# Expert phase: activation transposes moved from the tensor engine to the SP DMA queue, with new hi/lo layouts, semaphore bases and weight-chunk load schedule

A Trainium2 kernel in raw Bass, reviewed for correctness before it was run.

## The reference

~~~python
import numpy as np
import jax
import jax.numpy as jnp
def _softmax(x, axis=-1):
    return jax.nn.softmax(x, axis=axis)
def _gelu(x):
    return jax.nn.gelu(x, approximate=True)
def _silu(x):
    return jax.nn.silu(x)
def _sigmoid(x):
    return jax.nn.sigmoid(x)
def _layernorm(x, axis=-1, eps=1e-05):
    m = jnp.mean(x, axis=axis, keepdims=True)
    v = jnp.var(x, axis=axis, keepdims=True)
    return (x - m) / jnp.sqrt(v + eps)
def _scatter_add(tgt, idx, src, axis=0):
    return tgt.at[idx].add(src)
def _segment_sum(src, seg, n):
    return jax.ops.segment_sum(src, seg, n)
kernel_name = 'mk_xattn_ffn_d1_seqx_r2_03801f'
def setup_inputs(seed: int=0):
    np.random.seed(seed)
    _w = jnp.asarray
    def _rec_inputs():
        import jax
        import jax.numpy as jnp
        _rk = jax.random.key(seed)
        x = 7.22e-05 + 1 * jax.random.normal(jax.random.fold_in(_rk, 1), (4, 1024, 1024), jnp.float32)
        _lenS = 1024 - jax.random.randint(jax.random.fold_in(_rk, 7), (4,), 0, max(1, 1024 // 4) + 1, jnp.int32)
        _lenS2 = 1024 - jax.random.randint(jax.random.fold_in(_rk, 8), (4,), 0, max(1, 1024 // 4) + 1, jnp.int32)
        _ctx_1024P = jax.random.normal(jax.random.fold_in(_rk, 11), (4, 16, 512), jnp.float32)
        _ctx_1024c = jax.random.dirichlet(jax.random.fold_in(_rk, 511), 0.3 * jnp.ones((16,), jnp.float32), (4, 1024))
        _ctx_1024t = jnp.einsum('bsk,bkd->bsd', _ctx_1024c, _ctx_1024P)
        _ctx_1024t = _ctx_1024t * jax.lax.rsqrt(jnp.mean(jnp.square(_ctx_1024t)) + 1e-12) * 0.953939
        ctx_1024 = 2.81802e-05 + 1.00001 * (_ctx_1024t + 0.3 * jax.random.normal(jax.random.fold_in(_rk, 611), (4, 1024, 512), jnp.float32))
        return (x, ctx_1024)
    x, ctx_1024 = _rec_inputs()
    def _L0_xattn_setup():
        import jax, jax.numpy as jnp
        import numpy as np
        key = jax.random.key(seed)
        ks = jax.random.split(key, 6)
        B, L, N, C, D = (8, 256, 1024, 512, 128)
        return {'teacher_logits': jax.random.normal(ks[0], (B, L, N), dtype=jnp.float32), 'teacher_features': jax.random.normal(ks[1], (B, N, C), dtype=jnp.float32), 'Wq': jax.random.normal(ks[2], (D, C), dtype=jnp.float32) * (1.0 / np.sqrt(C)), 'bq': jnp.zeros((D,), dtype=jnp.float32), 'Wk': jax.random.normal(ks[3], (D, C), dtype=jnp.float32) * (1.0 / np.sqrt(C)), 'bk': jnp.zeros((D,), dtype=jnp.float32)}
    _L0_xattn_all = _L0_xattn_setup()
    _L0_xattn_in = {k: v for k, v in _L0_xattn_all.items() if k in ('Wq', 'bq', 'Wk', 'bk')}
    del _L0_xattn_all
    def _L0_ffn_setup():
        import jax, jax.numpy as jnp
        import numpy as np
        SWIGLU_ALPHA = 1.702
        SWIGLU_LIMIT = 7.0
        B, S, H, E, K, I = (2, 1024, 1024, 32, 4, 512)
        key = jax.random.key(seed)
        ks = jax.random.split(key, 8)
        return {'hidden_states': jax.random.normal(ks[0], (B, S, H), jnp.float32), 'gate_w': jax.random.normal(ks[1], (E, H), jnp.float32) * 0.02, 'gate_b': jnp.zeros((E,), jnp.float32), 'w_gate': jax.random.normal(ks[2], (E, H, I), jnp.float32) * 0.02, 'b_gate': jnp.zeros((E, I), jnp.float32), 'w_up': jax.random.normal(ks[3], (E, H, I), jnp.float32) * 0.02, 'b_up': jnp.zeros((E, I), jnp.float32), 'w_down': jax.random.normal(ks[4], (E, I, H), jnp.float32) * 0.02, 'b_down': jnp.zeros((E, H), jnp.float32)}
    _L0_ffn_all = _L0_ffn_setup()
    _L0_ffn_in = {k: v for k, v in _L0_ffn_all.items() if k in ('gate_w', 'gate_b', 'w_gate', 'b_gate', 'w_up', 'b_up', 'w_down', 'b_down')}
    del _L0_ffn_all
    return {'x': x, 'ctx_1024': ctx_1024, 'L0_xattn_Wq': _L0_xattn_in['Wq'], 'L0_xattn_bq': _L0_xattn_in['bq'], 'L0_xattn_Wk': _L0_xattn_in['Wk'], 'L0_xattn_bk': _L0_xattn_in['bk'], 'L0_ffn_gate_w': _L0_ffn_in['gate_w'], 'L0_ffn_gate_b': _L0_ffn_in['gate_b'], 'L0_ffn_w_gate': _L0_ffn_in['w_gate'], 'L0_ffn_b_gate': _L0_ffn_in['b_gate'], 'L0_ffn_w_up': _L0_ffn_in['w_up'], 'L0_ffn_b_up': _L0_ffn_in['b_up'], 'L0_ffn_w_down': _L0_ffn_in['w_down'], 'L0_ffn_b_down': _L0_ffn_in['b_down']}
def reference(x, ctx_1024, L0_xattn_Wq, L0_xattn_bq, L0_xattn_Wk, L0_xattn_bk, L0_ffn_gate_w, L0_ffn_gate_b, L0_ffn_w_gate, L0_ffn_b_gate, L0_ffn_w_up, L0_ffn_b_up, L0_ffn_w_down, L0_ffn_b_down):
    import jax
    import jax.numpy as jnp
    def _L0_xattn_ref(teacher_logits, teacher_features, Wq, bq, Wk, bk):
        import jax, jax.numpy as jnp
        import numpy as np
        query = jnp.einsum('bnc,dc->bnd', teacher_features, Wq) + bq
        key = jnp.einsum('bnc,dc->bnd', teacher_features, Wk) + bk
        energy = jnp.einsum('bnd,bmd->bnm', query, key)
        attention = jax.nn.softmax(energy, axis=-1)
        x_m = jnp.einsum('bln,bmn->blm', teacher_logits, attention)
        return x_m
    def _L0_ffn_ref(hidden_states, gate_w, gate_b, w_gate, b_gate, w_up, b_up, w_down, b_down):
        import jax, jax.numpy as jnp
        import numpy as np
        SWIGLU_ALPHA = 1.702
        SWIGLU_LIMIT = 7.0
        B, S, H, E, K, I = (2, 1024, 1024, 32, 4, 512)
        Bb, Ss, Hh = hidden_states.shape
        x = hidden_states.reshape(-1, Hh)
        logits = x @ gate_w.T + gate_b
        topk_logits, topk_idx = jax.lax.top_k(logits, K)
        topk_weight = jax.nn.softmax(topk_logits.astype(jnp.float32), axis=-1)
        flat_idx = topk_idx.reshape(-1)
        xs = jnp.repeat(x, K, axis=0)
        order = jnp.argsort(flat_idx)
        xt = xs[order]
        gid = flat_idx[order]
        group_sizes = jnp.bincount(flat_idx, length=E).astype(jnp.int32)
        gate = jax.lax.ragged_dot(xt, w_gate, group_sizes) + b_gate[gid]
        up = jax.lax.ragged_dot(xt, w_up, group_sizes) + b_up[gid]
        gate = jnp.minimum(gate, SWIGLU_LIMIT)
        up = jnp.clip(up, -SWIGLU_LIMIT, SWIGLU_LIMIT)
        glu = gate * jax.nn.sigmoid(SWIGLU_ALPHA * gate)
        activated = (up + 1.0) * glu
        outs = jax.lax.ragged_dot(activated, w_down, group_sizes) + b_down[gid]
        inv = jnp.argsort(order)
        outs = outs[inv].reshape(-1, K, Hh)
        y = jnp.sum(outs * topk_weight[..., None], axis=1).astype(x.dtype)
        return y.reshape(Bb, Ss, Hh)
    x = x + _L0_xattn_ref(_layernorm(x, axis=-1), ctx_1024, L0_xattn_Wq, L0_xattn_bq, L0_xattn_Wk, L0_xattn_bk)
    x = x + _L0_ffn_ref(_layernorm(x, axis=-1), L0_ffn_gate_w, L0_ffn_gate_b, L0_ffn_w_gate, L0_ffn_b_gate, L0_ffn_w_up, L0_ffn_b_up, L0_ffn_w_down, L0_ffn_b_down)
    return x
_drawn_inputs = setup_inputs
def setup_inputs(seed=0):
    import zlib
    import numpy as np
    out = dict(_drawn_inputs(seed))
    spreads = {'L0_xattn_bq': (0.0, 0.1),
     'L0_xattn_bk': (0.0, 0.8),
     'L0_ffn_gate_b': (0.0, 0.1),
     'L0_ffn_b_gate': (0.0, 0.572),
     'L0_ffn_b_up': (0.0, 0.8),
     'L0_ffn_b_down': (0.0, 0.1)}
    factors = {}
    for name, (base, spread) in spreads.items():
        noise = np.random.default_rng([zlib.crc32(name.encode()), seed]).standard_normal(out[name].shape)
        drawn = base * np.exp(spread * noise) if base else spread * noise
        out[name] = jnp.asarray(drawn.astype(out[name].dtype))
    for name, factor in factors.items():
        out[name] = (out[name] * factor).astype(out[name].dtype)
    return out
~~~

## The kernel before

This version passed the check below.

Parts that the change does not touch are left out, as marked.

~~~python
from contextlib import ExitStack
import concourse.bass as bass
from concourse import mybir
ALU = mybir.AluOpType
ACT = mybir.ActivationFunctionType
AX_X = mybir.AxisListType.X
F32 = mybir.dt.float32
F16 = mybir.dt.float16
I32 = mybir.dt.int32
U32 = mybir.dt.uint32
P = 128
EPS = 1e-5
ALPHA = 1.702
LIMIT = 7.0
TOPK = 4
LO, HI = 0, 1
PASSES = ((HI, HI), (HI, LO), (LO, HI))
S_ROWS = 256.0
S_PROB = 16384.0
S_W = 256.0
S_ACT = 256.0
CHUNK = 2048
RING = 3
MIN_TILES = 3
class Tally:
# ... lines 26 to 30 left out
    def now(self):
        return self.base + self.n
def alone(eng, sem, value, passed):
    eng.wait_ge(sem, value)
    eng.sem_inc(passed, 1)
# ... lines 36 to 45 left out
def xattn_moe_kernel(nc, x, ctx_in, Wq, bq, Wk, bk, gate_w, gate_b, w_gate, b_gate, w_up, b_up,
                     w_down, b_down, acc):
    B, L, H = x.shape
    C = ctx_in.shape[2]
    D = Wq.shape[0]
    E, _, I = w_gate.shape
    T = B * L
    NT = L // P
    KH, KC, KI = H // P, C // P, I // P
    HALF = 512
    assert L == H == 1024 and D == P and acc.shape[0] == T + P
    SLOTS = E * T
    NCHUNK = 3 * KH * I // CHUNK
    MAXT = 256
# ... lines 60 to 62 left out
    xn_tab = nc.dram_tensor("xn_tab", (T + P, 2 * H), F16, kind="Internal").ap()
    xn_rows = xn_tab.rearrange("(n p) h -> n p h", p=P)
    slots = nc.dram_tensor("slots", (SLOTS + 2 * P, 4), I32, kind="Internal").ap()
    with ExitStack() as whole:
        ident = whole.enter_context(nc.sbuf_tensor("ident", [P, P], F32))
        tile_start = whole.enter_context(nc.sbuf_tensor("tile_start", [1, 64], I32))
        slot_row = whole.enter_context(nc.sbuf_tensor("slot_row", [1, MAXT], I32))
        W = whole.enter_context(nc.sbuf_tensor("W", [P, 2, 2, NCHUNK * CHUNK], F16))
        stage = whole.enter_context(nc.sbuf_tensor("stage", [P, RING, CHUNK], F32))
        s_stage = [whole.enter_context(nc.semaphore(f"chunk_in{r}")) for r in range(RING)]
        s_whi = whole.enter_context(nc.semaphore("weights_hi"))
        s_wlo = whole.enter_context(nc.semaphore("weights_lo"))
# ... lines 75 to 82 left out
        def cut_hi(act, e, par, c):
            act.wait_ge(s_stage[c % RING], 32 * e + 16 * (c // RING) + 16)
            act.activation(W[:, par, HI, c * CHUNK:(c + 1) * CHUNK], stage[:, c % RING, :], ACT.Copy, scale=S_W).then_inc(s_whi, 1)
        def cut_lo(dve, e, par, c):
            dve.wait_ge(s_whi, NCHUNK * e + c + 1)
            dve.scalar_tensor_tensor(out=W[:, par, LO, c * CHUNK:(c + 1) * CHUNK], in0=stage[:, c % RING, :], scalar=S_W,
                                     in1=W[:, par, HI, c * CHUNK:(c + 1) * CHUNK], op0=ALU.mult, op1=ALU.subtract).then_inc(s_wlo, 1)
        attention_and_routing(nc, locals())
        experts(nc, locals())
def attention_and_routing(nc, g):
    B, L, H, C, D, E, T = g["B"], g["L"], g["H"], g["C"], g["D"], g["E"], g["T"]
    NT, KH, KC, HALF, SLOTS, MAXT = g["NT"], g["KH"], g["KC"], g["HALF"], g["SLOTS"], g["MAXT"]
# ... lines 95 to 98 left out
    with ExitStack() as ctx:
        def sb(name, shape, dt):
            return ctx.enter_context(nc.sbuf_tensor(name, shape, dt))
        def psum(name, shape, dt):
            return ctx.enter_context(nc.psum_tensor(name, shape, dt))
        def sem(name):
            return ctx.enter_context(nc.semaphore(name))
        xr = sb("xr", [P, 2, H], F32)
        XT = sb("XT", [P, KH, L, 2], F16)
# ... lines 108 to 115 left out
        WT = sb("WT", [P, 2, KC, D], F32)
# ... lines 117 to 157 left out
        AT = W_flat[:, :, 0:2 * KH * L].rearrange("p a (c k l) -> p a c k l", c=2, k=KH)
# ... lines 159 to 198 left out
        s_sc = sem("prob_scale_ready")
        s_ahi = sem("prob_hi")
        s_alo = sem("prob_lo")
        s_AT = sem("prob_transposed")
        s_ATev = sem("probT_evacuated")
# ... lines 204 to 233 left out
        CTX_STEPS = range(2, 2 + NT // 2)
# ... lines 235 to 270 left out
        def _(sp):
            for t in range(2):
                sp.sem_inc(s_xnout[t], 16)
            def load_x(dst, sems, b, t):
                sp.dma_start(dst[:, t % 2, :], x_rows[at(nc, b, B - 1), t].rearrange("o p h -> (o p) h")).then_inc(sems[t % 2], 16)
# ... lines 276 to 293 left out
            zero = x2T[:, :, :].rearrange("p k q -> p (k q)")
            sp.dma_start(xn_rows[T // P], zero.bitcast(F16)).then_inc(s_padout, 16)
            sp.dma_start(acc_rows[T // P], zero).then_inc(s_padout, 16)
            for t in range(2):
# ... lines 298 to 301 left out
            def step(s, b1, b2, more):
                if b1 is None and s == 2:
                    for done in (s_xs, s_alo, s_xlo, s_E):
                        sp.wait_ge(done, B * NT)
                    for c in range(RING):
                        g["load_chunk"](sp, 0, c)
                def next_x1():
                    alone(sp, s_xs, tile(b1, s + 1), s_past)
                    if s < NT - 2:
                        load_x(x1, s_x1, batch(b1), s + 2)
                    else:
                        load_x(x1, s_x1, batch(following(b1)), s + 2 - NT)
                def next_ctx():
                    alone(sp, s_cT, per(NT // 2, b1, NT), s_past)
                    load_ctx(batch(b1) + 2)
                if b1 is not None:
# ... lines 318 to 320 left out
                if b2 is not None and s < NT:
                    n = tile(b2, s)
                    sp.wait_ge(s_x2, tile(b2, s + 1))
                    sp.dma_start(acc_rows[bass.ds(n, 1)].rearrange("o p h -> (o p) h"), xr[:, s % 2, :]).then_inc(s_x2out[s % 2], 16)
                    sp.wait_ge(s_lo2, tile(b2, s + 1))
                    sp.dma_start(xn_rows[bass.ds(n, 1)].rearrange("o p h -> (o p) h"),
                                 x2h[:, s % 2].rearrange("p h a -> p (h a)")).then_inc(s_xnout[s % 2], 16)
                    if s < NT - 2 or b1 is not None:
                        alone(sp, s_x2out[s % 2], per(8 * NT, b2, 16 * (s // 2 + 1)), s_past)
                        load_x(xr, s_xr, batch(b2 if s < NT - 2 else following(b2)), (s + 2) % NT)
                    if b1 is None:
                        sp.wait_ge(s_wlo, s - 1)
                        g["load_chunk"](sp, 0, s - 2 + RING)
            schedule(sp, step, prepare)
            for t in range(2):
                sp.wait_ge(s_x2out[t], 16 * B * NT // 2)
            for t in range(2):
                sp.wait_ge(s_xnout[t], 16 * (B * NT // 2 + 1))
        @block.gpsimd
        def _(pool):
            pool.memset(ident[:], 0.0).then_inc(s_const, 1)
            pool.memset(ones[:], 1.0).then_inc(s_const, 1)
            pool.memset(before[:], 1.0).then_inc(s_const, 1)
            pool.memset(upto[:], 1.0).then_inc(s_const, 1)
            pool.memset(seen[:], 0.0).then_inc(s_const, 1)
            pool.wait_ge(s_const, 5)
            pool.affine_select(out=ident[:], in_=ident[:], compare_op=ALU.not_equal, fill=1.0, base=0,
                               pattern=[[-1, P]], channel_multiplier=1).then_inc(s_const, 1)
            pool.affine_select(out=before[:], in_=before[:], compare_op=ALU.is_gt, fill=0.0, base=0,
# ... lines 350 to 366 left out
            def step(s, b1, b2, more):
                if b2 is not None and first(b2) and s == 1:
                    pool.wait_ge(s_padout, 16 * 5)
                if b1 is not None:
                    guarded(pool, more if s < 2 else None, lambda: inverse_root(0, tile(b1, s + 1)))
                done = lagged(b2, s, 2)
                if done:
                    bt, n = done
                    alone(pool, s_pack, tile(bt, n + 1), s_past)
                    for k in range(TOPK):
                        pool.indirect_dma_start(
                            out=slots[:, :], out_offset=bass.IndirectOffsetOnAxis(dest[:, n % 2, k:k + 1], 0),
                            in_=pack[:, n % 2, k, :], in_offset=None).then_inc(s_slotout[n % 2], 16)
                if b2 is not None and s < NT:
                    inverse_root(1, tile(b2, s + 1))
            schedule(pool, step, lambda: None)
            for t in range(2):
                pool.wait_ge(s_slotout[t], 16 * TOPK * (B * NT // 2))
        @block.scalar
        def _(act):
            for n in range(2 * KC + KH):
                act.wait_ge(s_wT, n + 1)
                if n < 2 * KC:
                    act.activation(WT[:, n // KC, n % KC, :], psT[:, n % 2 * HALF:n % 2 * HALF + D], ACT.Copy).then_inc(s_wTev, 1)
                else:
                    act.activation(gateT[:, n - 2 * KC, :], psT[:, n % 2 * HALF:n % 2 * HALF + E], ACT.Copy).then_inc(s_wTev, 1)
            def context(bk, pair):
                act.wait_ge(s_cT, per(NT // 2, bk, pair + 1))
                act.activation(cxT[:, :, pair * 2 * P:(pair + 1) * 2 * P].rearrange("p c (t q) -> p t c q", t=2),
                               psT[:, :].rearrange("p (t c q) -> p t c q", t=2, c=KC), ACT.Copy).then_inc(s_cTev, 1)
            def prepare():
                for pair in range(NT // 2):
                    context((0, 0), pair)
                act.wait_ge(s_padout, 16 * 5)
            def step(s, b1, b2, more):
# ... lines 402 to 406 left out
                def attention_out(bk, m):
                    act.wait_ge(s_AT, tile(bk, m + 1))
                    dst = AT[:, par(bk), :, :, m * P:(m + 1) * P].rearrange("p o a k q -> p (o a) k q")
                    act.activation(dst, psT_pairs, ACT.Copy).then_inc(s_ATev, 1)
                def hi_parts():
                    act.wait_ge(s_sc, tile(b1, s + 1))
                    act.activation(ah[:, s % 2, :, HI], prob[:], ACT.Copy, scale=sc[:, 0:1]).then_inc(s_ahi, 1)
                    act.wait_ge(s_xs, tile(b1, s + 1))
                    act.activation(xnh[:, :, HI], xs[:], ACT.Copy, scale=S_ROWS).then_inc(s_xhi, 1)
                def rows_out(s):
                    act.wait_ge(s_xT, tile(b1, s + 1))
                    act.activation(XT_w[:, :, s * P:(s + 1) * P], psT[:, :].rearrange("p (k q) -> p k q", q=P),
                                   ACT.Copy).then_inc(s_xTev, 1)
                if b1 is not None:
                    guarded(act, own, exponent)
                    if s >= 1 and b2 is not None:
                        guarded(act, own, lambda: attention_out(b1, s - 1))
                    elif s >= 1:
                        if s - 1 in CTX_STEPS:
# ... lines 426 to 429 left out
                if late:
                    bt, n = late
                    act.wait_ge(s_xnout[n % 2], per(8 * NT, bt, 16 * (n // 2 + 1)))
                    act.wait_ge(s_xs2, tile(bt, n + 1))
                    act.activation(x2h[:, n % 2, :, HI], xs2[:], ACT.Copy, scale=S_ROWS).then_inc(s_hi2, 1)
                if b1 is not None:
                    guarded(act, own, hi_parts)
                    if s >= 1 and b2 is None:
                        attention_out(b1, s - 1)
                if late:
                    act.wait_ge(s_x2T, tile(bt, n + 1))
                    act.activation(x2T[:], psT[:, :].rearrange("p (k q) -> p k q", q=P), ACT.Copy).then_inc(s_x2Tev, 1)
                if b1 is not None and b2 is not None:
                    if s in CTX_STEPS:
                        guarded(act, more, lambda: context(following(b1), s - CTX_STEPS[0]))
                    guarded(act, own, lambda: rows_out(s))
                elif b1 is not None and s == NT - 1:
                    rows_out(s)
# ... lines 448 to 460 left out
        def _(pe):
            pe.wait_ge(s_const, 8)
            pe.wait_ge(s_small, 16 * 6)
            for n in range(2 * KC + KH):
# ... lines 465 to 467 left out
                if n < 2 * KC:
                    pe.transpose(dst[:, 0:D], wqk_in[:, n // KC, n % KC * P:(n % KC + 1) * P], ident[:]).then_inc(s_wT, 1)
                else:
                    k = n - 2 * KC
                    pe.transpose(dst[:, 0:E], gate_in[:, k * P:(k + 1) * P], ident[0:E, 0:E]).then_inc(s_wT, 1)
            pe.wait_ge(s_wTev, 2 * KC + KH)
            pe.wait_ge(s_ready, 1)
# ... lines 475 to 513 left out
            def step(s, b1, b2, more):
# ... lines 515 to 522 left out
                if b1 is not None and s >= 1:
                    def attention_in():
                        alone(pe, s_xTev, tile(b1, s), s_past)
                        pe.wait_ge(s_alo, tile(b1, s))
                        transpose_words(ah_w[(s - 1) % 2], s_AT)
                    guarded(pe, own, attention_in)
                if b2 is not None and s == 0:
                    alone(pe, s_xTev, tile(b2, NT), s_past)
                    pe.wait_ge(s_alo, tile(b2, NT))
                    transpose_words(ah_w[(NT - 1) % 2], s_AT)
                if b2 is not None and s < NT:
# ... lines 534 to 595 left out
        def _(dve):
# ... lines 597 to 618 left out
            def queries_and_keys(bk):
                for n in range(4):
                    dve.wait_ge(s_qk, per(4, bk, n + 1))
                    dve.tensor_scalar(qk[:, n // 2, n % 2 * HALF:(n % 2 + 1) * HALF], quarter[n],
                                      bqk[:, n // 2:n // 2 + 1], None, ALU.add).then_inc(s_qkev, 1)
            def step(s, b1, b2, more):
# ... lines 625 to 636 left out
                def lo_parts():
                    dve.wait_ge(s_ahi, tile(b1, s + 1))
                    dve.wait_ge(s_sc, tile(b1, s + 1))
                    dve.scalar_tensor_tensor(out=ah[:, s % 2, :, LO], in0=prob[:], scalar=sc[:, 0:1],
                                             in1=ah[:, s % 2, :, HI], op0=ALU.mult, op1=ALU.subtract).then_inc(s_alo, 1)
                    dve.wait_ge(s_xhi, tile(b1, s + 1))
                    dve.scalar_tensor_tensor(out=xnh[:, :, LO], in0=xs[:], scalar=S_ROWS, in1=xnh[:, :, HI],
                                             op0=ALU.mult, op1=ALU.subtract).then_inc(s_xlo, 1)
                if b1 is not None:
                    guarded(dve, own, maximum_and_norm)
                late, latest = lagged(b2, s, 1), lagged(b2, s, 2)
                if late:
                    bt, n = late
                    dve.wait_ge(s_hi2, tile(bt, n + 1))
                    dve.scalar_tensor_tensor(out=x2h[:, n % 2, :, LO], in0=xs2[:], scalar=S_ROWS, in1=x2h[:, n % 2, :, HI],
                                             op0=ALU.mult, op1=ALU.subtract).then_inc(s_lo2, 1)
                if latest:
# ... lines 654 to 658 left out
                    for k in range(TOPK):
                        v.inc(dve.tensor_tensor_reduce(out=junk[:, k, :], in0=oh[:, j, k, :], in1=rk[:], scale=1.0, scalar=0.0,
                                                       op0=ALU.mult, op1=ALU.add, accum_out=dest_f[:, k:k + 1]))
                    alone(dve, v.sem, v.now(), s_past)
                    if n < 2 and not isinstance(bt[0], int):
                        with dve.If(bt[0] > 0):
                            alone(dve, s_slotout[j], per(8 * NT * TOPK, bt, 0), s_past)
                    else:
                        dve.wait_ge(s_slotout[j], per(8 * NT * TOPK, bt, 16 * TOPK * (n // 2)))
# ... lines 668 to 671 left out
                    v.inc(dve.tensor_copy(pack[:, j, :, 1].bitcast(F32), wt[:]))
                    v.inc(dve.tensor_scalar(pack[:, j, :, 2].bitcast(F32), wt[:], 1.0 / (S_ACT * S_W), None, ALU.mult))
                    v.inc(dve.tensor_copy(pack[:, j, :, 0], tok[:].to_broadcast([P, TOPK])))
                    dve.wait_ge(v.sem, v.now())
                    dve.tensor_tensor(seen[:], seen[:], mask[:, j, :], ALU.add).then_inc(s_seen, 1)
                    dve.tensor_scalar(tok[:], tok[:], float(P), None, ALU.add).then_inc(s_pack, 1)
                    alone(dve, s_pack, tile(bt, n + 1), s_past)
                    assert v.n == 11
                if b1 is not None:
                    guarded(dve, own, lo_parts)
                if late:
# ... lines 683 to 686 left out
                    dve.tensor_tensor(lg[:], psR[:, 0:E], gb[:], ALU.add).then_inc(s_lgev, 1)
                    alone(dve, s_lgev, tile(bt, n + 1), s_past)
                    link(v, dve.max(v8[:, j, :], lg[:]))
                    dve.tensor_scalar(nv0[:, j:j + 1], v8[:, j, 0:1], -1.0, None, ALU.mult).then_inc(s_nv0, 1)
# ... lines 691 to 697 left out
                if b2 is not None and s < NT:
                    dve.wait_ge(s_xr[s % 2], per(8 * NT, b2, 16 * (s // 2 + 1)))
                    dve.wait_ge(s_xm, tile(b2, s + 1))
                    dve.scalar_tensor_tensor(out=xr[:, s % 2, :], in0=product_of(s, b1)[:], scalar=1.0 / (S_ROWS * S_PROB),
                                             in1=xr[:, s % 2, :], op0=ALU.mult, op1=ALU.add).then_inc(s_x2, 1)
                    alone(dve, s_x2, tile(b2, s + 1), s_past)
                    if late:
                        alone(dve, s_x2T, tile(b2, s), s_past)
                    layernorm(1, xs2[:], xr[:, s % 2, :], s_xs2, tile(b2, s))
                    if b1 is None and s >= 3:
                        g["cut_lo"](dve, 0, 0, s - 3)
                if b1 is not None and s == NT - 1:
                    guarded(dve, more, lambda: queries_and_keys(following(b1)))
            schedule(dve, step, lambda: queries_and_keys((0, 0)))
            z = Tally(s_once, first.n)
            dve.wait_ge(s_tail, 1)
# ... lines 714 to 734 left out
def experts(nc, g):
    H, E, I, T = g["H"], g["E"], g["I"], g["T"]
    KH, KI, HALF, NCHUNK, MAXT = g["KH"], g["KI"], g["HALF"], g["NCHUNK"], g["MAXT"]
    slots, xn_tab, acc = g["slots"], g["xn_tab"], g["acc"]
    ident, tile_start, slot_row = g["ident"], g["tile_start"], g["slot_row"]
    W, stage, s_whi, s_wlo = g["W"], g["stage"], g["s_whi"], g["s_wlo"]
    load_chunk, cut_hi, cut_lo = g["load_chunk"], g["cut_hi"], g["cut_lo"]
    PAIRS = E // 2
    PER_W = NCHUNK // 3
    CUT = [[0, 1], [2, 3], [4, 5]]
    LOAD = [[3, 4], [5], [6, 7, 8]]
    assert NCHUNK == 6 and len(CUT) == MIN_TILES
    with ExitStack() as ctx:
        def sb(name, shape, dt):
            return ctx.enter_context(nc.sbuf_tensor(name, shape, dt))
        def psum(name, shape, dt):
            return ctx.enter_context(nc.psum_tensor(name, shape, dt))
        def sem(name):
            return ctx.enter_context(nc.semaphore(name))
        bias = sb("bias", [P, 2, 2 * I + H], F32)
        idxg = sb("idxg", [P, 4], I32)
        idxs = sb("idxs", [P, 4], I32)
        xg = sb("xg", [P, 2 * H], F16)
        xT = sb("xT", [P, KH, P, 2], F16)
        gt = sb("gt", [P, I], F32)
        sg = sb("sg", [P, I], F32)
        up = sb("up", [P, I], F32)
        av = sb("av", [P, I], F32)
        ahl = sb("ahl", [P, I, 2], F16)
        aT = sb("aT", [P, KI, P, 2], F16)
        y = sb("y", [P, H], F32)
        xg_w = xg[:, :].bitcast(F32)
        ahl_w = ahl[:, :, :].rearrange("p i a -> p (i a)").bitcast(F32)
        psG = psum("psG", [P, HALF], F32)
        psU = psum("psU", [P, HALF], F32)
        psX = psum("psX", [P, KH * P], F32)
        psA = psum("psA", [P, KI * P], F32)
        psY = psum("psY", [P, 2 * HALF], F32)
        s_past = sem("waits_passed")
        s_bias = sem("bias_in")
        s_idxg = sem("gather_idx_in")
        s_idxs = sem("scatter_idx_in")
        s_xg = sem("rows_gathered")
        s_scat = sem("rows_added")
        s_added = sem("tile_added")
        s_G = sem("gate_done")
        s_U = sem("up_done")
        s_X = sem("x_transposed")
        s_A = sem("act_transposed")
        s_Y = sem("down_done")
        s_gread = sem("gate_read")
        s_gmin = sem("gate_clipped")
        s_sig = sem("sigmoid_done")
        s_glu = sem("glu_done")
        s_uread = sem("up_read")
        s_uclip = sem("up_clipped")
        s_act = sem("act_ready")
        s_ahi = sem("act_hi")
        s_alo = sem("act_lo")
        s_xTev = sem("xT_evacuated")
        s_aTev = sem("aT_evacuated")
        s_y0 = sem("y_weighted")
        s_y = sem("y_ready")
        block = ctx.enter_context(nc.Block())
        def start_of(eng, e):
            return eng.value_load(tile_start[0:1, at(nc, e, E)], min_val=0, max_val=MAXT - 4)
        def last_tile(eng):
            return eng.value_load(tile_start[0:1, E + 1:E + 2], min_val=0, max_val=MAXT - 5)
        def load_bias(sp, e, par):
            for lo, hi, src in ((0, I, g["b_gate"]), (I, 2 * I, g["b_up"]), (2 * I, 2 * I + H, g["b_down"])):
                sp.dma_start(bias[:, par, lo:hi], src[at(nc, e, E - 1), :].to_broadcast([P, hi - lo])).then_inc(s_bias, 16)
        def load_slots(sp, dst, i, done):
            row = sp.value_load(slot_row[0:1, at(nc, i, MAXT - 1)], min_val=0, max_val=slots.shape[0] - P)
            sp.dma_start(dst[:], slots[bass.ds(row, P), :]).then_inc(done, 16)
        @block.sync
        def _(sp):
            load_slots(sp, idxg, 0, s_idxg)
            load_bias(sp, 0, 0)
            sp.wait_ge(s_xg, 16)
            load_slots(sp, idxg, 1, s_idxg)
            def step(i, e, j, more, prev_guard):
                sp.wait_ge(s_xg, 16 * i + 32)
                load_slots(sp, idxg, i + 2, s_idxg)
                def prev():
                    alone(sp, s_added, i, s_past)
                    load_slots(sp, idxs, i - 1, s_idxs)
                guarded(sp, prev_guard, prev)
                if j is not None:
                    def loads():
                        for c in LOAD[j]:
                            alone(sp, s_wlo, NCHUNK * e + NCHUNK + c - RING + 1, s_past)
                            load_chunk(sp, e + 1, c)
                    guarded(sp, more[j], loads)
            with sp.Fori(0, PAIRS) as pair:
                for par in range(2):
                    e = pair * 2 + par
                    t0, t1 = start_of(sp, e), start_of(sp, e + 1)
                    some = pair < PAIRS - 1
                    more = [None if par == 0 else some] * 2 + [some]
                    for j in range(MIN_TILES):
                        step(t0 + j, e, j, more, pair > 0 if par == 0 and j == 0 else None)
                    if par == 0:
                        sp.wait_ge(s_y, t0 + 1)
                        load_bias(sp, e + 1, 1 - par)
                    else:
                        with sp.If(some):
                            sp.wait_ge(s_y, t0 + 1)
                            load_bias(sp, e + 1, 1 - par)
                    with sp.If(t1 > t0 + MIN_TILES):
                        with sp.Fori(t0 + MIN_TILES, t1) as i:
                            step(i, e, None, None, None)
            tt = start_of(sp, E)
            alone(sp, s_added, tt, s_past)
            load_slots(sp, idxs, tt - 1, s_idxs)
            alone(sp, s_idxg, 16 * tt + 32, s_past)
        @block.gpsimd
        def _(pool):
            def gather(i):
                alone(pool, s_idxg, 16 * i + 16, s_past)
                pool.indirect_dma_start(out=xg[:], out_offset=None, in_=xn_tab[:, :],
                                        in_offset=bass.IndirectOffsetOnAxis(idxg[:, 0:1].bitcast(U32), 0)).then_inc(s_xg, 16)
            def scatter(i):
                alone(pool, s_y, i + 1, s_past)
                pool.indirect_dma_start(out=acc[:, :], out_offset=bass.IndirectOffsetOnAxis(idxs[:, 0:1].bitcast(U32), 0),
                                        in_=y[:], in_offset=None, compute_op=ALU.add).then_inc(s_scat, 16)
            pool.sem_inc(s_added, 1)
            tt = start_of(pool, E)
            last = last_tile(pool)
            gather(0)
# ... lines 864 to 870 left out
            with pool.Fori(1, last) as j:
                pool.wait_ge(s_X, j + 3)
                gather(j + 3)
                pool.wait_ge(s_scat, 16 * j)
                pool.sem_inc(s_added, 1)
                scatter(j)
            pool.wait_ge(s_scat, 16 * last)
            pool.sem_inc(s_added, 1)
            scatter(tt - 1)
            alone(pool, s_xg, 16 * tt + 32, s_past)
            alone(pool, s_scat, 16 * tt, s_past)
        @block.scalar
        def _(act):
            def evac_x(i):
                act.wait_ge(s_X, i + 1)
                act.activation(xT[:].rearrange("p k q a -> p (k q a)").bitcast(F32), psX[:], ACT.Copy).then_inc(s_xTev, 1)
            def evac_a(i):
                act.wait_ge(s_A, i + 1)
                act.activation(aT[:].rearrange("p k q a -> p (k q a)").bitcast(F32), psA[:], ACT.Copy).then_inc(s_aTev, 1)
            def weigh_y(i):
                act.wait_ge(s_idxs, 16 * i + 16)
                act.wait_ge(s_added, i + 1)
                act.wait_ge(s_Y, i + 1)
                act.activation(y[:], psY[:], ACT.Copy, scale=idxs[:, 2:3].bitcast(F32)).then_inc(s_y0, 1)
            act.sem_inc(s_y0, 1)
            evac_x(0)
            def step(i, e, par, t0, j, more, prev_guard):
                def free_gate_up():
                    alone(act, s_U, t0, s_past)
                def cut_one(n):
                    c = CUT[j][n]
                    if c == 0:
                        guarded(act, prev_guard, free_gate_up)
                    if c == 2 * PER_W:
                        act.wait_ge(s_Y, t0 + 1)
                    cut_hi(act, e + 1, 1 - par, c)
                if j is not None:
                    guarded(act, more, lambda: cut_one(0))
                act.wait_ge(s_gmin, i + 1)
                act.activation(sg[:], gt[:], ACT.Sigmoid, scale=ALPHA).then_inc(s_sig, 1)
                guarded(act, prev_guard, lambda: evac_a(i - 1))
                if j is not None:
                    guarded(act, more, lambda: cut_one(1))
                evac_x(i + 1)
                act.wait_ge(s_act, i + 1)
                act.activation(ahl[:, :, HI], av[:], ACT.Copy, scale=S_ACT).then_inc(s_ahi, 1)
                guarded(act, prev_guard, lambda: weigh_y(i - 1))
            with act.Fori(0, PAIRS) as pair:
                for par in range(2):
                    e = pair * 2 + par
                    t0, t1 = start_of(act, e), start_of(act, e + 1)
                    for j in range(MIN_TILES):
                        step(t0 + j, e, par, t0, j, pair < PAIRS - 1 if par else None,
                             pair > 0 if par == 0 and j == 0 else None)
                    with act.If(t1 > t0 + MIN_TILES):
                        with act.Fori(t0 + MIN_TILES, t1) as i:
                            step(i, e, par, t0, None, None, None)
            tt = start_of(act, E)
            evac_a(tt - 1)
            weigh_y(tt - 1)
        @block.vector
        def _(dve):
            def finish_y(i, par):
                dve.wait_ge(s_y0, i + 2)
                dve.scalar_tensor_tensor(out=y[:], in0=bias[:, par, 2 * I:], scalar=idxs[:, 1:2].bitcast(F32), in1=y[:],
                                         op0=ALU.mult, op1=ALU.add).then_inc(s_y, 1)
            def step(i, e, par, j, more, prev_guard):
                if j == 0:
# ... lines 939 to 944 left out
                if j is not None:
                    guarded(dve, more, lambda: cut_lo(dve, e + 1, 1 - par, CUT[j][0]))
                dve.wait_ge(s_sig, i + 1)
                dve.tensor_tensor(gt[:], gt[:], sg[:], ALU.mult).then_inc(s_glu, 1)
                dve.wait_ge(s_U, i + 1)
                dve.scalar_tensor_tensor(out=up[:], in0=psU[:], scalar=1.0 / (S_ROWS * S_W), in1=bias[:, par, I:2 * I],
                                         op0=ALU.mult, op1=ALU.add).then_inc(s_uread, 1)
                dve.wait_ge(s_uread, i + 1)
                dve.tensor_scalar(up[:], up[:], LIMIT, -LIMIT, ALU.min, ALU.max).then_inc(s_uclip, 1)
                dve.wait_ge(s_glu, i + 1)
                dve.wait_ge(s_uclip, i + 1)
                dve.scalar_tensor_tensor(out=av[:], in0=up[:], scalar=1.0, in1=gt[:], op0=ALU.add, op1=ALU.mult).then_inc(s_act, 1)
                if j is not None:
                    guarded(dve, more, lambda: cut_lo(dve, e + 1, 1 - par, CUT[j][1]))
                dve.wait_ge(s_ahi, i + 1)
                dve.scalar_tensor_tensor(out=ahl[:, :, LO], in0=av[:], scalar=S_ACT, in1=ahl[:, :, HI],
                                         op0=ALU.mult, op1=ALU.subtract).then_inc(s_alo, 1)
                guarded(dve, prev_guard, lambda: finish_y(i - 1, 1 - par if j == 0 else par))
            with dve.Fori(0, PAIRS) as pair:
                for par in range(2):
                    e = pair * 2 + par
                    t0, t1 = start_of(dve, e), start_of(dve, e + 1)
                    for j in range(MIN_TILES):
                        step(t0 + j, e, par, j, pair < PAIRS - 1 if par else None, pair > 0 if par == 0 and j == 0 else None)
                    with dve.If(t1 > t0 + MIN_TILES):
                        with dve.Fori(t0 + MIN_TILES, t1) as i:
                            step(i, e, par, None, None, None)
            tt = start_of(dve, E)
            finish_y(tt - 1, 1)
        @block.tensor
        def _(pe):
# ... lines 976 to 978 left out
                for k in range(KH):
                    for n, (a, c) in enumerate(PASSES):
                        op = pe.matmul(ps[:], xT[:, k, :, a], weights(par, c, offset + k * I, I),
                                       start=k == 0 and n == 0, stop=k == KH - 1 and n == 2)
                op.then_inc(done, 1)
            def transpose_rows():
                for n in range(KH):
                    op = pe.transpose(psX[:, n * P:(n + 1) * P], xg_w[:, n * P:(n + 1) * P], ident[:])
                op.then_inc(s_X, 1)
            def transpose_act(i):
                pe.wait_ge(s_ahi, i + 1)
                pe.wait_ge(s_alo, i + 1)
                for n in range(KI):
                    op = pe.transpose(psA[:, n * P:(n + 1) * P], ahl_w[:, n * P:(n + 1) * P], ident[:])
                op.then_inc(s_A, 1)
            def down(i, par):
                pe.wait_ge(s_aTev, i + 1)
                pe.wait_ge(s_y0, i + 1)
                for h in range(2):
                    for k in range(KI):
                        for n, (a, c) in enumerate(PASSES):
                            op = pe.matmul(psY[:, h * HALF:(h + 1) * HALF], aT[:, k, :, a],
                                           weights(par, c, 2 * KH * I + k * H + h * HALF, HALF),
                                           start=k == 0 and n == 0, stop=k == KI - 1 and n == 2)
                op.then_inc(s_Y, 1)
            def step(i, e, par, first, prev_guard):
                def weights_cut(chunks):
                    if first:
                        alone(pe, s_wlo, NCHUNK * e + chunks, s_past)
                pe.wait_ge(s_xTev, i + 1)
                weights_cut(PER_W)
                guarded(pe, prev_guard, lambda: pe.wait_ge(s_gread, i))
                rows_times(psG, par, 0, s_G)
                def between():
                    transpose_act(i - 1)
                    pe.wait_ge(s_uread, i)
                guarded(pe, prev_guard, between)
                weights_cut(2 * PER_W)
                rows_times(psU, par, KH * I, s_U)
                pe.wait_ge(s_xg, 16 * i + 32)
                transpose_rows()
                guarded(pe, prev_guard, lambda: down(i - 1, 1 - par if first else par))
                weights_cut(3 * PER_W)
            pe.wait_ge(s_xg, 16)
            transpose_rows()
            with pe.Fori(0, PAIRS) as pair:
                for par in range(2):
                    e = pair * 2 + par
                    t0, t1 = start_of(pe, e), start_of(pe, e + 1)
                    step(t0, e, par, True, pair > 0 if par == 0 else None)
                    with pe.Fori(t0 + 1, t1) as i:
                        step(i, e, par, False, None)
            tt = start_of(pe, E)
            transpose_act(tt - 1)
            down(tt - 1, 1)
_INS = ["x", "ctx_1024", "L0_xattn_Wq", "L0_xattn_bq", "L0_xattn_Wk", "L0_xattn_bk", "L0_ffn_gate_w", "L0_ffn_gate_b",
        "L0_ffn_w_gate", "L0_ffn_b_gate", "L0_ffn_w_up", "L0_ffn_b_up", "L0_ffn_w_down", "L0_ffn_b_down"]
def kernel(**inputs):
    import numpy as _np
    import concourse.bacc as _bacc
    from concourse import mybir as _mybir
    from concourse.bass_utils import run_bass_kernel_spmd as _run
    nc = _bacc.Bacc("TRN2", target_bir_lowering=False, num_devices=1)
    arrays, args = {}, []
    for name in _INS:
        a = _np.ascontiguousarray(inputs[name])
        arrays[f"in_{name}"] = a
        args.append(nc.dram_tensor(f"in_{name}", a.shape, _mybir.dt.from_np(a.dtype), kind="ExternalInput").ap())
    b, l, h = inputs["x"].shape
    args.append(nc.dram_tensor("acc", (b * l + P, h), _mybir.dt.float32, kind="ExternalOutput").ap())
# ... lines 1049 to 1052 left out
~~~

## The change

The change takes the transpose of the expert activations off the tensor engine. The fp16 hi and lo halves are stored as two contiguous blocks of `ahl`, and one `dma_start_transpose` per tile on the SP queue writes them straight into `aT`. This removes four PE transposes, the `psA` bank and the ScalarE evacuation for each tile. Weight-chunk loads are spread evenly as two per step so that SP reaches each transpose early, and `s_Y` starts at one so that the first transpose needs no special case.

~~~diff
--- before.py
+++ after.py
@@ -327,9 +327,9 @@
                                  x2h[:, s % 2].rearrange("p h a -> p (h a)")).then_inc(s_xnout[s % 2], 16)
                     if s < NT - 2 or b1 is not None:
                         alone(sp, s_x2out[s % 2], per(8 * NT, b2, 16 * (s // 2 + 1)), s_past)
                         load_x(xr, s_xr, batch(b2 if s < NT - 2 else following(b2)), (s + 2) % NT)
-                    if b1 is None:
+                    if b1 is None and s < NT - 1:
                         sp.wait_ge(s_wlo, s - 1)
                         g["load_chunk"](sp, 0, s - 2 + RING)
             schedule(sp, step, prepare)
             for t in range(2):
@@ -741,9 +741,9 @@
     load_chunk, cut_hi, cut_lo = g["load_chunk"], g["cut_hi"], g["cut_lo"]
     PAIRS = E // 2
     PER_W = NCHUNK // 3
     CUT = [[0, 1], [2, 3], [4, 5]]
-    LOAD = [[3, 4], [5], [6, 7, 8]]
+    LOAD = [[2, 3], [4, 5], [6, 7]]
     assert NCHUNK == 6 and len(CUT) == MIN_TILES
     with ExitStack() as ctx:
         def sb(name, shape, dt):
             return ctx.enter_context(nc.sbuf_tensor(name, shape, dt))
@@ -759,17 +759,15 @@
         gt = sb("gt", [P, I], F32)
         sg = sb("sg", [P, I], F32)
         up = sb("up", [P, I], F32)
         av = sb("av", [P, I], F32)
-        ahl = sb("ahl", [P, I, 2], F16)
-        aT = sb("aT", [P, KI, P, 2], F16)
+        ahl = sb("ahl", [P, 2, I], F16)
+        aT = sb("aT", [P, 2 * KI, P], F16)
         y = sb("y", [P, H], F32)
         xg_w = xg[:, :].bitcast(F32)
-        ahl_w = ahl[:, :, :].rearrange("p i a -> p (i a)").bitcast(F32)
         psG = psum("psG", [P, HALF], F32)
         psU = psum("psU", [P, HALF], F32)
         psX = psum("psX", [P, KH * P], F32)
-        psA = psum("psA", [P, KI * P], F32)
         psY = psum("psY", [P, 2 * HALF], F32)
         s_past = sem("waits_passed")
         s_bias = sem("bias_in")
         s_idxg = sem("gather_idx_in")
@@ -779,9 +777,8 @@
         s_added = sem("tile_added")
         s_G = sem("gate_done")
         s_U = sem("up_done")
         s_X = sem("x_transposed")
-        s_A = sem("act_transposed")
         s_Y = sem("down_done")
         s_gread = sem("gate_read")
         s_gmin = sem("gate_clipped")
         s_sig = sem("sigmoid_done")
@@ -791,9 +788,9 @@
         s_act = sem("act_ready")
         s_ahi = sem("act_hi")
         s_alo = sem("act_lo")
         s_xTev = sem("xT_evacuated")
-        s_aTev = sem("aT_evacuated")
+        s_aT = sem("act_transposed")
         s_y0 = sem("y_weighted")
         s_y = sem("y_ready")
         block = ctx.enter_context(nc.Block())
         def start_of(eng, e):
@@ -811,12 +808,17 @@
             load_slots(sp, idxg, 0, s_idxg)
             load_bias(sp, 0, 0)
             sp.wait_ge(s_xg, 16)
             load_slots(sp, idxg, 1, s_idxg)
+            def transpose_act(i):
+                alone(sp, s_alo, i + 1, s_past)
+                alone(sp, s_Y, i + 1, s_past)
+                sp.dma_start_transpose(out=aT[:, :, :], in_=ahl[:].rearrange("p a i -> p (a i)")).then_inc(s_aT, 16)
             def step(i, e, j, more, prev_guard):
                 sp.wait_ge(s_xg, 16 * i + 32)
                 load_slots(sp, idxg, i + 2, s_idxg)
                 def prev():
+                    transpose_act(i - 1)
                     alone(sp, s_added, i, s_past)
                     load_slots(sp, idxs, i - 1, s_idxs)
                 guarded(sp, prev_guard, prev)
                 if j is not None:
@@ -843,8 +845,9 @@
                     with sp.If(t1 > t0 + MIN_TILES):
                         with sp.Fori(t0 + MIN_TILES, t1) as i:
                             step(i, e, None, None, None)
             tt = start_of(sp, E)
+            transpose_act(tt - 1)
             alone(sp, s_added, tt, s_past)
             load_slots(sp, idxs, tt - 1, s_idxs)
             alone(sp, s_idxg, 16 * tt + 32, s_past)
         @block.gpsimd
@@ -883,15 +886,12 @@
         def _(act):
             def evac_x(i):
                 act.wait_ge(s_X, i + 1)
                 act.activation(xT[:].rearrange("p k q a -> p (k q a)").bitcast(F32), psX[:], ACT.Copy).then_inc(s_xTev, 1)
-            def evac_a(i):
-                act.wait_ge(s_A, i + 1)
-                act.activation(aT[:].rearrange("p k q a -> p (k q a)").bitcast(F32), psA[:], ACT.Copy).then_inc(s_aTev, 1)
             def weigh_y(i):
                 act.wait_ge(s_idxs, 16 * i + 16)
                 act.wait_ge(s_added, i + 1)
-                act.wait_ge(s_Y, i + 1)
+                act.wait_ge(s_Y, i + 2)
                 act.activation(y[:], psY[:], ACT.Copy, scale=idxs[:, 2:3].bitcast(F32)).then_inc(s_y0, 1)
             act.sem_inc(s_y0, 1)
             evac_x(0)
             def step(i, e, par, t0, j, more, prev_guard):
@@ -901,20 +901,19 @@
                     c = CUT[j][n]
                     if c == 0:
                         guarded(act, prev_guard, free_gate_up)
                     if c == 2 * PER_W:
-                        act.wait_ge(s_Y, t0 + 1)
+                        act.wait_ge(s_Y, t0 + 2)
                     cut_hi(act, e + 1, 1 - par, c)
                 if j is not None:
                     guarded(act, more, lambda: cut_one(0))
                 act.wait_ge(s_gmin, i + 1)
                 act.activation(sg[:], gt[:], ACT.Sigmoid, scale=ALPHA).then_inc(s_sig, 1)
-                guarded(act, prev_guard, lambda: evac_a(i - 1))
                 if j is not None:
                     guarded(act, more, lambda: cut_one(1))
                 evac_x(i + 1)
                 act.wait_ge(s_act, i + 1)
-                act.activation(ahl[:, :, HI], av[:], ACT.Copy, scale=S_ACT).then_inc(s_ahi, 1)
+                act.activation(ahl[:, HI, :], av[:], ACT.Copy, scale=S_ACT).then_inc(s_ahi, 1)
                 guarded(act, prev_guard, lambda: weigh_y(i - 1))
             with act.Fori(0, PAIRS) as pair:
                 for par in range(2):
                     e = pair * 2 + par
@@ -925,9 +924,8 @@
                     with act.If(t1 > t0 + MIN_TILES):
                         with act.Fori(t0 + MIN_TILES, t1) as i:
                             step(i, e, par, t0, None, None, None)
             tt = start_of(act, E)
-            evac_a(tt - 1)
             weigh_y(tt - 1)
         @block.vector
         def _(dve):
             def finish_y(i, par):
@@ -956,9 +954,9 @@
                 dve.scalar_tensor_tensor(out=av[:], in0=up[:], scalar=1.0, in1=gt[:], op0=ALU.add, op1=ALU.mult).then_inc(s_act, 1)
                 if j is not None:
                     guarded(dve, more, lambda: cut_lo(dve, e + 1, 1 - par, CUT[j][1]))
                 dve.wait_ge(s_ahi, i + 1)
-                dve.scalar_tensor_tensor(out=ahl[:, :, LO], in0=av[:], scalar=S_ACT, in1=ahl[:, :, HI],
+                dve.scalar_tensor_tensor(out=ahl[:, LO, :], in0=av[:], scalar=S_ACT, in1=ahl[:, HI, :],
                                          op0=ALU.mult, op1=ALU.subtract).then_inc(s_alo, 1)
                 guarded(dve, prev_guard, lambda: finish_y(i - 1, 1 - par if j == 0 else par))
             with dve.Fori(0, PAIRS) as pair:
                 for par in range(2):
@@ -984,21 +982,15 @@
             def transpose_rows():
                 for n in range(KH):
                     op = pe.transpose(psX[:, n * P:(n + 1) * P], xg_w[:, n * P:(n + 1) * P], ident[:])
                 op.then_inc(s_X, 1)
-            def transpose_act(i):
-                pe.wait_ge(s_ahi, i + 1)
-                pe.wait_ge(s_alo, i + 1)
-                for n in range(KI):
-                    op = pe.transpose(psA[:, n * P:(n + 1) * P], ahl_w[:, n * P:(n + 1) * P], ident[:])
-                op.then_inc(s_A, 1)
             def down(i, par):
-                pe.wait_ge(s_aTev, i + 1)
+                alone(pe, s_aT, 16 * i + 16, s_past)
                 pe.wait_ge(s_y0, i + 1)
                 for h in range(2):
                     for k in range(KI):
                         for n, (a, c) in enumerate(PASSES):
-                            op = pe.matmul(psY[:, h * HALF:(h + 1) * HALF], aT[:, k, :, a],
+                            op = pe.matmul(psY[:, h * HALF:(h + 1) * HALF], aT[:, a * KI + k, :],
                                            weights(par, c, 2 * KH * I + k * H + h * HALF, HALF),
                                            start=k == 0 and n == 0, stop=k == KI - 1 and n == 2)
                 op.then_inc(s_Y, 1)
             def step(i, e, par, first, prev_guard):
@@ -1008,18 +1000,16 @@
                 pe.wait_ge(s_xTev, i + 1)
                 weights_cut(PER_W)
                 guarded(pe, prev_guard, lambda: pe.wait_ge(s_gread, i))
                 rows_times(psG, par, 0, s_G)
-                def between():
-                    transpose_act(i - 1)
-                    pe.wait_ge(s_uread, i)
-                guarded(pe, prev_guard, between)
+                guarded(pe, prev_guard, lambda: alone(pe, s_uread, i, s_past))
                 weights_cut(2 * PER_W)
                 rows_times(psU, par, KH * I, s_U)
                 pe.wait_ge(s_xg, 16 * i + 32)
                 transpose_rows()
                 guarded(pe, prev_guard, lambda: down(i - 1, 1 - par if first else par))
                 weights_cut(3 * PER_W)
+            pe.sem_inc(s_Y, 1)
             pe.wait_ge(s_xg, 16)
             transpose_rows()
             with pe.Fori(0, PAIRS) as pair:
                 for par in range(2):
@@ -1028,9 +1018,8 @@
                     step(t0, e, par, True, pair > 0 if par == 0 else None)
                     with pe.Fori(t0 + 1, t1) as i:
                         step(i, e, par, False, None)
             tt = start_of(pe, E)
-            transpose_act(tt - 1)
             down(tt - 1, 1)
 _INS = ["x", "ctx_1024", "L0_xattn_Wq", "L0_xattn_bq", "L0_xattn_Wk", "L0_xattn_bk", "L0_ffn_gate_w", "L0_ffn_gate_b",
         "L0_ffn_w_gate", "L0_ffn_b_gate", "L0_ffn_w_up", "L0_ffn_b_up", "L0_ffn_w_down", "L0_ffn_b_down"]
 def kernel(**inputs):
~~~

## The check

The check is the build for the chip, then a run in the instruction-level simulator with its race detector on. The run must end, and the outputs must be finite and agree with the reference within bounds. The ways it can end:

A. it passes
B. a data race: two accesses to the same memory (SBUF, PSUM or DRAM) that nothing orders, a PSUM bank conflict among them
C. a semaphore race: a wait that different increments can meet, or an increment or clear that is not ordered with a wait and can change what the wait sees
D. deadlock or hang: instructions wait on each other for ever, whether the build finds the cycle, the simulator stops, or the run times out
E. NaN or inf turns up in an output or on the way
F. wrong values: finite, but they differ from the reference by more than the check allows
G. a read of memory that was never written or still holds another tile's data, or an access out of bounds
H. the build refuses the kernel: no space, an operand or instruction that the hardware rules do not allow, or a check of the builder such as low-precision accumulation
I. the chip stops the program with an error

## The review, before the run

**Chunk schedule.** The attention tail runs from s = 2. It used to load chunks 0..8 and now stops at chunk 7, because s = 6 gives 6-2+3 = 7. `LOAD = [[2, 3], [4, 5], [6, 7]]` continues at chunk 2 of the next expert, still six chunks per expert.
- Chunk 2 of expert 1 waits for `s_wlo` >= 6+2-3+1 = 6, the last reader of `stage[2]`.
- Chunks 2..5 belong to e+1 and chunks 6 and 7 to e+2, so the `more` guards still fit.
- `CUT[1]` uses chunks loaded in SP step 0, and `CUT[2]` uses those of step 1. Safe.

**`s_Y`.** PE adds one before any work, so `down(i)` brings it to i+2. `weigh_y` waits for i+2, the down-weight cut for t0+2, and `transpose_act(i)` for i+1, which is `down(i-1)`. Every base agrees, the tail included: `weigh_y(tt - 1)` waits for tt+1.

**`aT`.** The DMA writes it and PE reads it after `alone(pe, s_aT, 16 * i + 16, s_past)`. The next transpose waits for `down` through `s_Y`. Only one transpose is in flight, so the 16 increments cannot mix. Safe.

**Deadlock.** PE `down(i-1)` needs SP step i. That step needs gather i+1, `s_alo` >= i and `s_Y` >= i, all from earlier work. SP's chunk waits reach only the first cut of the same DVE step, and that cut precedes `down` in the chain. The bias wait `s_y` >= t0+1 follows SP step t0+2, while tile t0's transpose is in step t0+1. No cycle found.

**Layout and build.** `aT[:, a * KI + k, :]` matches a 128-column block transpose of `[P, 2*I]`: HI is blocks 0..3 and LO is 4..7. The dtype is two bytes, the issuer is an HWDGE queue and the destination is SBUF, which meets the constraints in the Trainium skill's "DMA: Bandwidth & Descriptors". No other stream transposes. Acceptance of a 3-D destination is the remaining build doubt. Numerics are unchanged, since the same fp16 halves reach the same passes.

**`ahl`, the place of least trust.** There is one buffer. ACT writes HI, DVE writes LO, and SP's DMA reads both. The read after the writes is ordered: `alone(sp, s_alo, i + 1, s_past)`, with DVE's own `s_ahi` wait before it. The reverse direction is the question: what keeps the tile i writes behind the DMA's read of tile i-1?

In the old code, ACT ran `evac_a(i - 1)` before `act.activation(ahl[:, :, HI], ...)`. Its wait on `s_A` proved that PE had finished reading `ahl`. That call is gone and nothing replaces it.

The main remaining waits before the HI write of step i are these:
- `s_act` >= i+1 leads to DVE, then `s_U` >= i+1, then PE's up product of tile i. PE's last `s_aT` wait before that product is in `down(i-2)`.
- `s_X` >= i+2 comes from `transpose_rows()` in PE step i, which precedes `down(i-1)`, the only place that waits for tile i-1's transpose.
- `s_xg` >= 16i+32 depends on an index load in SP step i-1, while transpose i-1 is in SP step i.
- The cuts use chunks loaded no later than SP step i-1.
- `weigh_y(i - 1)` would prove it through `s_Y` >= i+1, but it comes after the HI write.

With i = 1, ACT and DVE may rewrite `ahl` for tile 1 while the transpose of tile 0 is not known to have finished, or even started. DVE's LO write adds only `s_ahi`, so it is equally unprotected. Matmul time probably separates them in practice, about ten microseconds against a few for the DMA, but no semaphore does. A detector that follows semaphore order will report ACT's write against the DMA's read. An ACT wait on `s_aT` >= 16*i before the HI write would close it for both writers; with two `ahl` buffers the existing `s_Y` wait would suffice.

Chances: A 0.13, B 0.68, C 0.03, D 0.03, E 0.01, F 0.03, G 0.01, H 0.07, I 0.01.

Forecast: B

## The result

The version failed with a data race.

~~~text
RaceCondition: Single-core race (core 0)
WRITE(ahl) without proper synchronization with prior op READ(ahl) that updates act_transposed to 16, but this WRITE only waited on act_transposed >= 0. The prior op is SDMA packets on HWDGE queue of SP (qSPDynamicHW) engines 0,1,2,3,4,5,6,7,8,9,10,11,12,13,14,15 (#160 on engine 0).
Prior Instruction I-5797 :  SP DmaTransposeAnt out=[dt.float16@aT_set:[[1024, 128], [128, 8], [1, 128]]] in=[dt.float16@ahl_set:[[1024, 128], [1, 1024]]] tile_src_rows=16 tile_src_cols=128  update:S[act_transposed]+=16
Current Instruction I-6539 : ACT Activation wait:S[act_ready]>=R[Activation_tmp_6506] out=[dt.float16@ahl_set+512:[[1024, 128], [1, 512]]] in=[dt.float32@av_set:[[512, 128], [1, 512]], 0, 256, 0] func=ActivationFunctionType.Copy  update:S[act_hi]++1
Prior Instruction Traceback:
  File 
~~~

## The repair

A later version passed the same check. Against the failing version:

~~~diff
--- before.py
+++ after.py
@@ -905,18 +905,19 @@
                         act.wait_ge(s_Y, t0 + 2)
                     cut_hi(act, e + 1, 1 - par, c)
                 if j is not None:
                     guarded(act, more, lambda: cut_one(0))
                 act.wait_ge(s_gmin, i + 1)
                 act.activation(sg[:], gt[:], ACT.Sigmoid, scale=ALPHA).then_inc(s_sig, 1)
                 if j is not None:
                     guarded(act, more, lambda: cut_one(1))
                 evac_x(i + 1)
+                guarded(act, prev_guard, lambda: alone(act, s_aT, 16 * i, s_past))
                 act.wait_ge(s_act, i + 1)
                 act.activation(ahl[:, HI, :], av[:], ACT.Copy, scale=S_ACT).then_inc(s_ahi, 1)
                 guarded(act, prev_guard, lambda: weigh_y(i - 1))
             with act.Fori(0, PAIRS) as pair:
                 for par in range(2):
                     e = pair * 2 + par
                     t0, t1 = start_of(act, e), start_of(act, e + 1)
                     for j in range(MIN_TILES):
                         step(t0 + j, e, par, t0, j, pair < PAIRS - 1 if par else None,
~~~

## Why

**The fault.** `ahl` is a single buffer with three users per tile. ACT writes its HI half, DVE writes its LO half, and SP's `sp.dma_start_transpose(out=aT[:, :, :], in_=ahl[:]...)` reads both. After the change no wait keeps ACT's write for one tile behind the DMA's read for the tile before.

The old code had that order through `s_A`. `transpose_act` on PE raised `s_A`, and ACT ran `guarded(act, prev_guard, lambda: evac_a(i - 1))` before its HI write. `evac_a(i - 1)` waited for `s_A` >= i, so PE had finished reading `ahl`. The change deletes `evac_a` because no PSUM data is left to evacuate, and the read-before-overwrite order goes with it.

**Counting out the message.** The named read raises `act_transposed` to 16, so it is the first transpose, `transpose_act(0)`. The current instruction writes at `ahl_set+512`. Since `LO, HI = 0, 1`, that is the HI half.

The write belongs to tile 1. Tile 0's HI write comes before transpose 0, through `s_ahi` and `s_alo`. By tile 2's write, ACT has run `weigh_y(0)`, whose wait `s_Y` >= 2 implies `down(0)` and so `s_aT` >= 16. At tile 1's write, which follows neither way, ACT knows no more than `act_transposed >= 0`.

The waits around that write, with i = 1, are these (`s_gmin` >= 2 comes earlier on the chain that leads to `s_act` >= 2, so it adds nothing):
- `s_act` >= 2 comes from DVE, which waits for `s_U` >= 2. PE raises it in step 1 before `down(0)`, PE's first wait for `s_aT`.
- `evac_x(2)` waits for `s_X` >= 3. PE raises it in `transpose_rows()` of step 1, also before `down(0)`.
- That `transpose_rows()` waits for `s_xg` >= 48, so for gather 2 and `s_idxg` >= 48. SP issues that index load in step 0, while `transpose_act(0)` is in SP step 1.
- The cuts of chunks 2 and 3 use loads issued in SP step 0.
- `weigh_y(0)` would prove the read finished, but it comes after the write.

**The repair.** One line does it: `guarded(act, prev_guard, lambda: alone(act, s_aT, 16 * i, s_past))`, placed before the HI write. At step i it requires 16·i, which is the full completion of transposes 0 to i-1. For tile 1 that is 16, the value in the message. The guard skips only the first tile of all, where no earlier transpose exists.

The line covers DVE as well. DVE's LO write waits for `s_ahi` >= i+1, which ACT raises only after the new wait.

This is a cure and not a silencing. The added wait is on the completion of the very read that conflicted, and the repaired version passed with the detector on. It adds no cycle: transpose i-1 needs `s_alo` >= i, `s_Y` >= i and `s_xg` >= 16i+32, all supplied by work before ACT's step i write.

The chunk schedule, the `s_Y` base of one, the `aT` indexing and the removal of `psA` play no part. The repair leaves them untouched and passes.

**Not settled.** The printed report names one race, so whether the LO write would have been reported alone is not shown. It also does not show whether any byte was really overwritten early. Double-buffering `ahl` was not run.

## On a chip

The hazard is real on a chip: the Trainium skill's "Trainium Architecture — The Big Picture" says the engines run in parallel and synchronise only through semaphores, and no semaphore stood between this DMA read and ACT's or DVE's rewrite. If the transpose ran late enough, `aT` could mix two tiles' activations and finite wrong values could be added to `acc`. How often the timing would allow that is not shown by anything printed above.

## The review in hindsight

The review was right in both the letter and the place. The deciding step was asking what each deleted call had ordered besides its own data: "Its wait on `s_A` proved that PE had finished reading `ahl`. That call is gone and nothing replaces it." It then followed the remaining waits before the HI write, all but `s_gmin` and the `s_U` and `s_Y` waits before some cuts, back to their sources and found `weigh_y(i - 1)` on the wrong side. The ACT wait it proposed, `s_aT` >= 16*i, is the one the repair adds.

There is one real slip. "HI is blocks 0..3 and LO is 4..7" is reversed: `LO, HI = 0, 1` puts LO first, and the tool shows the HI write at offset 512. It did no harm, because `aT[:, a * KI + k, :]` uses the same constants.

The remark "about ten microseconds against a few for the DMA" is an estimate that no run shows, though the forecast did not rest on it. The doubt about a 3-D destination was unfounded, since the build accepted the transpose.

## What to carry to other kernels

When a step moves to another engine or queue, list every wait that the deleted code held and ask which buffer reuse each one protected, not only which data it delivered. For a single buffer, check the overwrite against the previous trip's read as well as the read against the write. A wait that would prove the read finished does not help if it stands after the overwrite in the engine's own order, so trace each earlier wait to its source and see whether that source lies beyond the read.
